# A change to a kernel

A Trainium2 kernel in raw Bass. Each change is traced through the code before it is run; then its result is given, and at the end why.

## The inputs

The reference program's inputs, by name, type and shape:

~~~text
x: float32 [4, 1024, 256]
ctx_768: float32 [4, 64, 192]
L0_xattn_Wq1: float32 [256, 1024]
L0_xattn_Wk1: float32 [256, 1024]
L0_xattn_Wv1: float32 [256, 1024]
L0_xattn_Wo1: float32 [1024, 256]
L0_xattn_bo1: float32 [256]
L0_xattn_Wq2: float32 [256, 1024]
L0_xattn_Wk2: float32 [192, 1024]
L0_xattn_Wv2: float32 [192, 1024]
L0_xattn_Wo2: float32 [1024, 256]
L0_xattn_bo2: float32 [256]
L0_xattn_Wp: float32 [256, 2048]
L0_xattn_bp: float32 [2048]
L0_xattn_W2: float32 [1024, 256]
L0_xattn_b2: float32 [256]
L0_xattn_g1: float32 [256]
L0_xattn_be1: float32 [256]
L0_xattn_g2: float32 [256]
L0_xattn_be2: float32 [256]
L0_xattn_g3: float32 [256]
L0_xattn_be3: float32 [256]
~~~

## The kernel

This version passes the check below. Parts that the changes do not touch are left out, as marked.

~~~python
from collections import namedtuple
from contextlib import ExitStack
import concourse.bass as bass
from concourse import mybir
from concourse.alu_op_type import AluOpType as ALU
F32 = mybir.dt.float32
F32R = mybir.dt.float32r
ACT = mybir.ActivationFunctionType
AX = mybir.AxisListType
PART = 128
BANK = 512
EPS = 1e-5
SEMAPHORES = """
# ... lines 14 to 18 left out
    scored attended acc_folded last_folded summed out1_product scored2 turned2 out2_product up_product down_product
    ctx_copied wq2T_in_v keys2_v ln_stats ln_agg ln_rstd ln_rows ln_negated hT_full_v hT_lo keys_changed split_lo first_queries_lo row_max max_in max_turned
    sum_totalled sum_inverted sum_inverse oT_scaled oT_hi oT_lo wo1_made_a wo1_lo wo1_stored wo1_lo_stored wo1_hi wo1_again wo1_last x1_added x2_added soft_max soft_sub soft_sum soft_inverse p2T_v gated u_lo y_added
# ... lines 22 to 28 left out
    def wait_ge(self, semaphore, value):
        if self.seen.get(semaphore.name, 0) < value:
            self.engine.wait_ge(semaphore, value)
            self.seen[semaphore.name] = value
def numbered(keys):
    return {key: i + 1 for i, key in enumerate(keys)}
def block_kernel(nc, x, ctx, Wq1, Wk1, Wv1, Wo1, bo1, Wq2, Wk2, Wv2, Wo2, bo2, Wp, bp, W2, b2,
# ... lines 36 to 47 left out
    TILES = N // PART
    CHUNKS = N // BANK
# ... lines 50 to 55 left out
    BC = PAIRS * CHUNKS
    NC = B * BC
    PRING = PAIRS + 1
    ARING = 2
    NT = B * TILES
    ROUNDS = NC * TILES
# ... lines 62 to 65 left out
    with stack:
        def sb(name, shape, dt=F32):
            return stack.enter_context(nc.sbuf_tensor(name, shape, dt))
        def ps(name, shape):
            return stack.enter_context(nc.psum_tensor(name, shape, F32))
        def overlay(*specs):
            with ExitStack() as scope:
                return [scope.enter_context(nc.sbuf_tensor(n, [PART, *shape], dt)) for n, shape, dt in specs]
        ident = sb("ident", [PART, PART])
        eps = sb("eps", [PART, 1])
        fetched = sb("fetched", [PART, B + 2])
        cols = sb("cols", [PART, 6, KT])
        bp_col = sb("bp_col", [PART, 2 * FT])
        rows = sb("rows", [PART, 3, DIM])
        xres = sb("xres", [PART, 2, TILES, DIM])
        hT = sb("hT", [PART, 2, KT, N], F32R)
        xn = sb("xn", [PART, TPC, DIM])
        stats = sb("stats", [PART, TPC, 6])
        mv1 = sb("mv1", [PART, TILES, 2])
        mv2 = sb("mv2", [PART, NT, 2])
        mv3 = sb("mv3", [PART, NT, 2])
        sd = sb("sd", [PART, NT])
        rs1 = sb("rs1", [PART, TILES])
        rs2 = sb("rs2", [PART, NT])
        rs3 = sb("rs3", [PART, NT])
        negmean = sb("negmean", [PART, TILES])
        nmax = sb("nmax", [PART, 2, TPC, CHUNKS])
        pick = sb("pick", [PART, PART], F32R)
        mask = sb("mask", [PART, TPC])
        SQUARE = 32
# ... lines 96 to 104 stand in the diff
            ("vT", [TILES, BANK], F32),
            ("acc", [ARING, 2, BANK], F32),
            ("shift", [BANK], F32R),
            ("qk1", [4 * N + BANK], F32R),
            ("sums", [2, BANK], F32),
            ("qk0", [4 * N + BANK], F32R),
            ("maxima_T", [PART], F32),
            ("raw_qk", [2, KT, PART], F32),
            ("wqk", [2, 2, 2, KT, PART], F32R),
            ("raw_v", [KT, BANK], F32),
            ("wv", [2, KT, BANK], F32R),
            ("wo1", [PAIRS, DIM], F32R))
        _, qk1_whole, _, qk0_whole = overlay(
            ("before_qk", [PRING * N + 3 * TILES * BANK + (2 * ARING + 1) * BANK], F32), ("qk1_whole", [4 * N + BANK], F32),
            ("sums_between", [2 * BANK], F32), ("qk0_whole", [4 * N + BANK], F32))
        PAIR = BANK // 2
        queries_whole = [tile[:, N:2 * N] for tile in (qk0_whole, qk1_whole)]
        keys_whole = [tile[:, 2 * N:3 * N].rearrange("p (c n) -> p c n", c=CHUNKS) for tile in (qk0_whole, qk1_whole)]
        queries1 = [tile[:, 0:2 * N].rearrange("p (w n) -> p w n", w=2) for tile in (qk0, qk1)]
        keys_lo = [tile[:, 2 * N:3 * N].rearrange("p (c n) -> p c n", c=CHUNKS) for tile in (qk0, qk1)]
        keys_hi = [tile[:, 3 * N:].rearrange("p (c n) -> p c n", c=CHUNKS) for tile in (qk0, qk1)]
        def key_part(P, w, r, jt):
            c, t = divmod(jt, TPC)
            start = t * PART if w else (t + 2) % TPC * PART
            return (keys_lo if w else keys_hi)[P % 2][r, c, start:start + PART]
        _, *places = overlay(("oT_kept", [PRING, N], F32),
                             *((f"oT_part{n}", [PAIRS, PART], F32R) for n in range(4)))
        oT_parts = (places[0:2], places[2:4])
# ... lines 133 to 136 left out
        _, wo1_in = overlay(
            ("kept_all", [(PRING + TILES) * N + TILES * BANK + (2 * ARING + 5) * BANK + 8 * N + PART
# ... lines 139 to 196 left out
        banks = {"S0a": SC[0][:, 0:BANK], "S0b": SC[0][:, BANK:], "S1a": SC[1][:, 0:BANK],
                 "S1b": SC[1][:, BANK:], "T0": FS[:, 0:BANK], "T1": FS[:, BANK:], "PV": PX[:, 0:BANK], "PJ": PX[:, BANK:]}
# ... lines 199 to 244 left out
            return ((s.ln_rows_a, TPC * rows_of_a[key]) if key in rows_of_a
                    else (s.ln_rows, TPC * rows_of_v[key]))
        def turned_by(key, k=KT - 1):
            return KT * turn_of[key] + k + 1
        def xf_loads(n):
            return n // 4 + (1 if n % 4 < CHUNKS else 0) - (1 if n >= NCH else 0)
        def weights_of(P):
            c = (P % PAIRS) * PART
            return slice(c, c + PART)
        CTX_BANKS = ("S0a", "S0b", "S1a", "S1b", "PV", "PJ")
        TURN_BANKS = ("T0", "T1", "PV", "PJ")
        WQ2_BANKS = ("PV", "PJ", "S1a", "S1b")
        def fold_banks(n):
            return CTX_BANKS[2 * n % 6], CTX_BANKS[2 * n % 6 + 1]
        PASS_BANKS = (("T0", "PV"), ("T1", "PJ"))
        PASS_PAIRS = (FS, PX)
        def next_part(C, n):
            return C, n // CHUNKS, n % CHUNKS
        def passed(C, t, half):
            return TILES * C + CHUNKS * t + half + 1
        def next_norm(b, c):
            return (1, CHUNKS * (b + 1) + c) if b + 1 < B else (2, c)
        def slot(C):
            P, c = divmod(C, CHUNKS)
            (b, n), D = divmod(C, BC), C // (4 * CHUNKS)
            jobs, between = [], []
            if n - BC + 4 in range(CHUNKS if b + 1 < B else 1):
                between += [("ln", next_norm(b, n - BC + 4), k) for k in range(KT)]
# ... lines 273 to 280 stand in the diff
                jobs += [("qk", after, 1 - c, "PV")]
            if after < B * PAIRS:
                jobs += [("qk", after, 3 - c, "PJ")]
            return jobs + [("out1", *tile, through[i % len(through)]) for i, tile in enumerate(out1_tiles(C))]
# ... lines 285 to 290 stand in the diff
        def ring_pieces(b):
            first = PAIRS * b % PRING
            m = min(PAIRS, PRING - first)
            return [(slice(first, first + m), slice(0, m))] + [(slice(0, PAIRS - m), slice(m, PAIRS))] * (m < PAIRS)
        def last_out1(i):
            return "S0a" if i == 3 else ("PJ", "PV")[(i + (i == 2)) % 2]
        def products_bank(C):
            return "S0a" if C + 3 < NC else "T0" if C + 2 < NC else "PV"
        LAST = range(3, TILES)
        def last_part(t):
            return TILES * (B - 1) + t - LAST[0] + 1
        def v_slot(D, jt):
            return jt
        @block.tensor
        def _(e):
            need = Waits(e)
            free = dict.fromkeys(banks, ((s.const, 0),))
            def bank_free(*names):
                for name in names:
                    for semaphore, value in free[name]:
                        need.wait_ge(semaphore, value)
            def turn_half(key, k, bank):
                need.wait_ge(*rows_there(key))
                need.wait_ge(s.const, 3)
                bank_free(bank)
                for j in range(TPC):
                    last = e.transpose(banks[bank][:, j * PART:(j + 1) * PART],
                                       xn[:, j, k * PART:(k + 1) * PART], ident[:, :])
                last.then_inc(s.ln_turned, 1)
                free[bank] = ((s.hT_lo, turned_by(key, k)),)
            def turn_norm(key, through=("T0", "T1")):
# ... lines 322 to 326 left out
            def rouse(n):
                need.wait_ge(s.const, 1)
                for _ in range(n):
                    e.matmul(banks["S1b"][0:DH, 0:DH], sums[:, 0, 0:DH], sums[:, 0, 0:DH], start=True, stop=True)
            def context_turn():
                for a in range(2):
                    for k, rows_k in ((0, PART), (1, CREST)):
# ... lines 334 to 339 left out
                        free[bank] = ((s.ctx_copied, 2 * a + k + 1),) + (((s.ctx_copied_a, a + 1),) if k else ())
            def context_products(g):
# ... lines 342 to 351 left out
                for n in range(4 * g, 4 * g + 4):
                    i, p = CTX_ORDER[n]
                    bank = CTX_BANKS[n % 6]
                    r = slice(n % 2 * CREST, (n % 2 + 1) * CREST)
# ... lines 356 to 358 left out
                    free[bank] = ((s.kv2_a, n + 1),)
            def turn_wq2():
                for k in range(KT):
                    for h in range(PAIRS // 4):
# ... lines 363 to 370 left out
                        free[bank] = ((s.wq2T_in_v if h else s.wq2T_in, k + 1),)
            def fold_keys(p):
# ... lines 373 to 376 left out
                for k in range(KT):
                    for head, bank in enumerate(fold_banks(p)):
                        r = slice(head * DH, (head + 1) * DH)
# ... lines 380 to 382 left out
                for semaphore, bank in zip((s.keys2_v, s.keys2_a), fold_banks(p)):
                    free[bank] = ((semaphore, p + 1),)
            def fold_values(n):
# ... lines 386 to 388 left out
                for o in range(2):
                    p = 2 * half + o
                    need.wait_ge(s.kv2_a, ctx_of[1, p])
                    for head, bank in enumerate(fold_banks(n % 2)):
                        r = slice(head * DH, (head + 1) * DH)
# ... lines 394 to 396 left out
                for head, bank in enumerate(fold_banks(n % 2)):
                    free[bank] = ((s.values2_a, 2 * n + head + 1),)
            def project_qk(P, u, bank="PJ"):
# ... lines 400 to 412 left out
                free[bank] = ((s.split_lo, keys_of[P, u]) if u < 2 else queries_rest((P, u)) if (P, u) in FIRST_QUERIES
                              else (s.queries_kept, queries_of[P, u] - len(FIRST_QUERIES)),)
            def project_v(D, jt, bank="PJ"):
# ... lines 416 to 423 left out
                free[bank] = ((s.v_copied, TILES * D + jt + 1),)
            def first_score(C, t, half, head):
                P, c = C // CHUNKS, C % CHUNKS
                bank = PASS_BANKS[head][half]
# ... lines 428 to 430 left out
                q0, r = c * BANK + t * PART, slice(head * DH, (head + 1) * DH)
# ... lines 432 to 434 left out
                last.then_inc(first_scored[head], 1)
                free[bank] = ((s.row_max, passed(C, t, half)),)
            def score(R, part, head):
                C, jt = R // TILES, R % TILES
                P, c = C // CHUNKS, C % CHUNKS
                bank, r = SC[R % 2][:, head * BANK:(head + 1) * BANK], slice(head * DH, (head + 1) * DH)
                fresh = jt % TPC < 2
                if part < len(TERMS):
                    need.wait_ge(s.queries_hi, queries_of[P, 2 + c])
                    need.wait_ge(*queries_rest((P, 2 + c)))
                    need.wait_ge(s.split_hi, keys_of[P, jt // TPC])
                    need.wait_ge(s.split_lo, keys_of[P, jt // TPC])
                    if part == 0:
                        bank_free(f"S{R % 2}" + "ab"[head])
                    h, w = TERMS[part]
                    last = e.matmul(bank, key_part(P, h, r, jt), queries1[P % 2][r, w, c * BANK:(c + 1) * BANK],
                                    start=(fresh and part == 0), stop=(not fresh and part == len(TERMS) - 1),
                                    skip_group_check=not fresh)
                elif fresh:
                    need.wait_ge(s.shift_in, C + 1)
                    need.wait_ge(s.const, 8)
                    last = e.matmul(bank, pick[r, :], shift[r, :], start=False, stop=True)
                if part == len(TERMS) - (0 if fresh else 1):
                    last.then_inc(s.scored, 1)
                    free[f"S{R % 2}" + "ab"[head]] = ((s.exponential, R + 1),)
            def attend(R):
                C, jt = R // TILES, R % TILES
                D, p = C // (4 * CHUNKS), C // CHUNKS % 4
                need.wait_ge(s.v_copied, TILES * D + jt + 1)
                need.wait_ge(s.exponential, R + 1)
                bank = products_bank(C)
                if jt == 0:
                    bank_free(bank)
                for head in range(2):
                    c0 = p * PART + head * DH
                    last = e.matmul(banks[bank][head * DH:(head + 1) * DH, :], vT[:, v_slot(D, jt), c0:c0 + DH],
                                    pT[:, jt, head, :], start=(jt == 0), stop=(jt == TILES - 1))
# ... lines 472 to 485 stand in the diff
                bank_free(bank)
                for p in range(PAIRS):
                    last = e.matmul(banks[bank][:, 0:DIM], oT[:, (PAIRS * b + p) % PRING, t * PART:(t + 1) * PART],
                                    wo1_in[:, p, :], start=(p == 0), stop=(p == PAIRS - 1))
                last.then_inc(s.out1_product, 1)
                free[bank] = ((s.x1_added, TILES * b + t + 1),)
            def out1_last(t, bank):
                b, parts = B - 1, (oT_last_hi, oT_last_lo)
                need.wait_ge(s.wo1_last, 32)
                need.wait_ge(s.oT_hi, last_part(t))
                bank_free(bank)
                for i, (o, w) in enumerate(TERMS):
                    need.wait_ge(s.oT_lo, last_part(t) if o else 0)
                    for p in range(PAIRS):
                        last = e.matmul(banks[bank][:, 0:DIM], parts[o][:, p, :], wo1_last[:, w, p, :],
                                        start=(i == p == 0), stop=(i == 2 and p == PAIRS - 1))
                last.then_inc(s.out1_product, 1)
                free[bank] = ((s.x1_added, TILES * b + t + 1),)
            def out1(b, t, bank):
                weights = (wo1_hi, wo1[:, :, :].rearrange("p q n -> p (q n)"))
                need.wait_ge(s.wo1_hi, 16 * (b + 1))
                need.wait_ge(s.wo1_lo, 4)
                need.wait_ge(s.oT_hi, TILES * b + t + 1)
                bank_free(bank)
                for i, (o, w) in enumerate(TERMS):
                    need.wait_ge(s.oT_lo, TILES * b + t + 1 if o else 0)
                    for p in range(PAIRS):
# ... lines 513 to 516 left out
                free[bank] = ((s.x1_added, TILES * b + t + 1),)
            def whole_array(jobs):
                for job in jobs:
# ... lines 520 to 523 left out
                    elif job[0] == "sum":
                        sum_quads(*job[1:])
# ... lines 526 to 529 left out
            def score2(i):
# ... lines 531 to 546 left out
                free[f"S{i % 2}a"] = ((s.exp2_first, i + 1),)
                free[f"S{i % 2}b"] = ((s.soft_sub, i + 1),)
            def turn2(i):
                for half in range(2):
# ... lines 551 to 558 left out
                    free[bank] = ((s.p2T_v, 2 * i + half + 1),)
            def out2(i):
                bank, j = ("PJ", "PV")[i % 2], i // TILES
# ... lines 562 to 573 left out
                free[bank] = ((s.x2_added, i + 1),)
            def ffn_up(c, f, halves=(1, 0)):
                i = c * FT + f
                q, o = f * 4 // FT, f % (FT // 4) * PART
                for which in halves:
# ... lines 579 to 588 left out
                    free[bank] = ((s.gelu if which else s.gated, i + 1),)
            def ffn_down(c, j):
                bank = ("PV", "PJ")[j % 2]
# ... lines 592 to 597 left out
                        last = e.matmul(banks[bank][:, 0:DIM], uT[c % 2][:, o, f, j * PART:(j + 1) * PART],
                                        w2[:, h, f, :], start=(i == f == 0), stop=(i == 2 and f == FT - 1))
                last.then_inc(s.down_product, 1)
                free[bank] = ((s.y_added, TPC * c + j + 1),)
            rouse(10)
            context_turn()
            rouse(4)
            for g in range(4):
                context_products(g)
                if g == 2:
                    turn_norm((1, 0))
            turn_wq2()
            turn_half((1, 1), 0, "T0")
            for p in range(PAIRS):
                if p == 5:
                    turn_half((1, 1), 1, "T1")
                fold_keys(p)
            for u, bank in zip((0, 2, 1), CTX_BANKS):
                project_qk(0, u, bank)
            for n in range(PAIRS // 2 * (B // 2)):
                fold_values(n)
                for head in range(2):
                    first_score(*next_part(0, n), head)
            for i in range(TILES):
                project_v(0, i, ("S0a", "S0b", "S1a", "S1b")[i % 4])
            project_qk(0, 3, "PJ")
            project_qk(1, 0, "S1a")
            project_qk(1, 2, "S1b")
# ... lines 626 to 632 stand in the diff
                    if C + 1 < NC:
                        for head in range(2):
                            first_score(*next_part(C + 1, jt), head)
                for jt in range(TILES):
                    attend(TILES * C + jt)
                whole_array(slot(C))
            for i in range(NT + 3):
                if i == NT + 2:
                    ffn_up(0, 0, (1,))
                if i >= NT:
                    out2(i - 3)
                if 0 <= i - 2 < NT:
                    turn2(i - 2)
                if i < NT:
                    score2(i)
                if i % TPC in (2, 3) and i // TPC + 1 < NCH:
                    turn_half((2, i // TPC + 1), i % TPC - 2, ("PJ", "PV")[i % 2])
                if 3 <= i < NT:
                    out2(i - 3)
                if i in LAST:
                    out1_last(i, last_out1(i))
# ... lines 654 to 660 stand in the diff
                for f in range(FT):
                    if c < NCH:
                        ffn_up(c, f, (1, 0) if c or f else (0,))
                    if f == 5 and c + 1 < NCH:
                        turn_norm((3, c + 1))
                    if c and f % 2 == 1:
                        ffn_down(c - 1, f // 2)
        @block.vector
        def _(e):
            need = Waits(e)
            def ln_stats(src, mv_of, key):
                n, slot = stat_of[key], stat_of[key] % TPC
                need.wait_ge(s.ln_agg, n - TPC if n > TPC else 0)
                e.bn_stats(stats[:, slot, :], src).then_inc(s.ln_stats, 1)
                need.wait_ge(s.ln_stats, n)
                e.bn_aggr(mv_of, stats[:, slot, :]).then_inc(s.ln_agg, 1)
            def stats1(b, t):
                if b == 0 and t < TPC:
                    need.wait_ge(s.x_first_loaded, 16)
                else:
                    need.wait_ge(x_loaded[b % 2], 16 * (b // 2 + 1))
                ln_stats(xres[:, b % 2, t, :], mv1[:, t, :], (1, TILES * b + t))
            def ln_inverse(rs, root):
                need.wait_ge(s.ln_root, root_of[root])
                e.reciprocal(rs, sd[:, 0:rs.shape[-1]]).then_inc(s.ln_rstd, 1)
            def negate_means(mv, b):
                need.wait_ge(s.ln_turned, KT * CHUNKS * b)
                e.tensor_scalar(negmean[:, :], mv, -1.0, None, ALU.mult).then_inc(s.ln_negated, 1)
# ... lines 689 to 706 left out
            def turn_half(key, k, bank):
                hi, lo = (hT[:, w, k, key[1] % 2 * BANK:(key[1] % 2 + 1) * BANK] for w in range(2))
                need.wait_ge(s.hT_hi, turned_by(key, k))
                if (key, k) in full_v:
                    need.wait_ge(s.cols_loaded, 64)
                    which = key[0] - 1
                    e.tensor_scalar(banks[bank], banks[bank], cols[:, 2 * which, k:k + 1],
                                    cols[:, 2 * which + 1, k:k + 1], ALU.mult, ALU.add).then_inc(s.hT_full_v, 1)
# ... lines 715 to 718 left out
            def turn_norm(key, through=("T0", "T1")):
# ... lines 720 to 750 left out
                                ALU.subtract).then_inc(s.split_lo, 1)
            def split_first_queries(P, u, bank):
                span = slice((u - 2) * BANK, (u - 1) * BANK)
                need.wait_ge(s.queries_hi, queries_of[P, u])
                hi, lo = (queries1[P % 2][:, w, span] for w in range(2))
                e.scalar_tensor_tensor(lo, banks[bank], SCALE, hi.bitcast(F32), ALU.mult, ALU.subtract
                                       ).then_inc(s.first_queries_lo, 1)
            def split_qk(P, u, bank="PJ"):
                (change_keys if u < 2 else split_first_queries)(P, u, bank)
            def row_max(C, t, half):
                need.wait_ge(s.max_in, C)
                for head in range(2):
                    need.wait_ge(first_scored[head], passed(C, t, half))
                e.tensor_reduce(nmax[:, :, t, half], PASS_PAIRS[half][:, :].rearrange("p (h n) -> p h n", h=2), AX.X, ALU.max,
                                negate=True).then_inc(s.row_max, 1)
            def gather_max(C):
                need.wait_ge(s.row_max, passed(C, TPC - 1, CHUNKS - 1))
                need.wait_ge(s.max_turned, C)
                need.wait_ge(s.maxima_zeroed, 1)
                e.tensor_reduce(maxima[:, :, 0:TPC], nmax[:, :, :, :], AX.X, ALU.min).then_inc(s.max_in, 1)
            def turn_max(C):
                need.wait_ge(s.max_in, C + 1)
                need.wait_ge(s.const, 8)
                need.wait_ge(s.shift_in, C)
                for head in range(2):
                    for q in range(0, PART, SQUARE):
                        last = e.transpose(maxima_T[head * DH:head * DH + SQUARE, q:q + SQUARE],
                                           maxima[q:q + SQUARE, head, :])
# ... lines 779 to 805 stand in the diff
                e.tensor_tensor(lo, wo1_in[:, 2 * q:2 * q + 2, :], hi.bitcast(F32), ALU.subtract).then_inc(s.wo1_lo, 1)
            def out1(b, t, bank="PJ"):
                need.wait_ge(s.out1_product, TILES * b + t + 1)
                need.wait_ge(s.bias_added, bias_of[1, TILES * b + t])
                e.tensor_tensor(xres[:, b % 2, t, :], banks[bank][:, 0:DIM], xres[:, b % 2, t, :], ALU.add
                                ).then_inc(s.x1_added, 1)
                need.wait_ge(s.x1_added, TILES * b + t + 1)
                ln_stats(xres[:, b % 2, t, :], mv2[:, TILES * b + t, :], (2, TILES * b + t))
            def whole_array(jobs):
                for job in jobs:
                    if job[0] == "qk" and job[2] < 2:
                        change_keys(*job[1:])
                    elif job[0] == "sum":
                        invert_sums(*job[1:])
                    elif job[0] == "out1":
                        out1(*job[1:])
                    elif job[0] == "ln":
                        turn_half(*job[1:])
            def split_keys(k, half):
                hi, lo = (keys_hl[0][:, w, k, half * BANK:(half + 1) * BANK] for w in range(2))
                need.wait_ge(s.keys2_hi, k + 1)
                last = e.tensor_tensor(lo, lo.bitcast(F32), hi.bitcast(F32), ALU.subtract)
                if half:
                    last.then_inc(s.keys2_lo_v, 1)
            def soften2(i):
                P3 = probs[i % 3][:, :].rearrange("p (h m) -> p h m", h=HEADS)
                need.wait_ge(s.exp2, i + 1)
                e.tensor_reduce(lsum2[:, i % 2, HA:], P3[:, HA:], AX.X, ALU.add).then_inc(s.soft_sum, 1)
                need.wait_ge(s.soft_sum, i + 1)
                need.wait_ge(s.scaled2, max(i - 1, 0))
                e.reciprocal(rsum2[:, i % 2, :], lsum2[:, i % 2, :]).then_inc(s.soft_inverse, 1)
            def exponential2(i):
# ... lines 838 to 844 left out
                e.tensor_reduce(nm, s3, AX.X, ALU.max, negate=True).then_inc(s.soft_max, 1)
                if i % TPC in (2, 3) and i // TPC + 1 < NCH:
                    turn_half((2, i // TPC + 1), i % TPC - 2, ("PJ", "PV")[i % 2])
                need.wait_ge(s.soft_max, i + 1)
                need.wait_ge(s.turned2, 2 * (i - 2) if i >= 3 else 0)
                need.wait_ge(s.shift_in, NC)
                e.tensor_tensor(P3[:, HB:], s3[:, HB:], nm[:, HB:].unsqueeze(2).to_broadcast([PART, HB, M]), ALU.add
                                ).then_inc(s.soft_sub, 1)
            def turn2(i):
                need.wait_ge(s.attended, ROUNDS)
                need.wait_ge(s.acc_folded, NC)
# ... lines 856 to 860 left out
            def out2(i):
# ... lines 862 to 864 left out
                e.tensor_tensor(rows_of, banks[("PJ", "PV")[i % 2]][:, 0:DIM], rows_of, ALU.add
# ... lines 866 to 868 left out
            def ffn_up(c, f):
# ... lines 870 to 874 left out
                e.scalar_tensor_tensor(u_full[:, i % 3, :], banks[("S0b", "S1b")[f % 2]], bp_col[:, f:f + 1],
                                       gate[:, i % 4, :], ALU.add, ALU.mult).then_inc(s.gated, 1)
# ... lines 877 to 881 left out
            def ffn_down(c, j):
                need.wait_ge(s.down_product, TPC * c + j + 1)
                need.wait_ge(s.bias3_added, c + 1)
                e.tensor_tensor(xf[:, c % 4, j, :], banks[("PV", "PJ")[j % 2]][:, 0:DIM], xf[:, c % 4, j, :],
                                ALU.add).then_inc(s.y_added, 1)
# ... lines 887 to 893 left out
            turn_half((1, 0), 0, "T0")
# ... lines 895 to 897 left out
            for p in range(PAIRS):
                fold_keys(p)
                if p == 1:
                    turn_half((1, 0), 1, "T1")
# ... lines 902 to 908 left out
            split_qk(0, 3, "PJ")
            split_qk(1, 0, "S1a")
            split_qk(1, 2, "S1b")
            for C in range(NC):
                b, n = divmod(C, BC)
                if C + 1 < NC:
                    for i in range(TILES):
                        row_max(*next_part(C + 1, i))
                    gather_max(C + 1)
                    turn_max(C + 1)
                if C + 1 < NC:
                    fold_last(C)
                if C == NC - 1:
                    split_keys(0, 0)
                    split_keys(0, 1)
                    split_keys(1, 0)
                if 1 <= C <= 4:
                    split_wo1(C - 1)
                if C:
                    fold_sums(C - 1)
                if b + 1 < B and 5 <= n < 5 + TILES // 2:
                    stats1(b + 1, 2 * (n - 5))
                    stats1(b + 1, 2 * (n - 5) + 1)
                if n == BC - 6:
                    if b + 1 < B:
                        ln_inverse(rs1[:, :], (1, b + 1))
                        negate_means(mv1[:, :, 0], b + 1)
                    else:
                        ln_inverse(rs2[:, 0:NT - TILES], (2, 0))
# ... lines 938 to 944 stand in the diff
                    fold_last(NC - 1)
                    fold_sums(NC - 1)
                if 0 <= i - 1 < NT:
                    soften2(i - 1)
                if i >= NT:
                    out2(i - 3)
                if 0 <= i - 2 < NT:
                    turn2(i - 2)
                if i < NT:
                    exponential2(i)
                if 3 <= i < NT:
                    out2(i - 3)
                if i in (TPC + 1, 2 * TPC + 1):
                    c = i // TPC + 1
                    ln_inverse(rs2[:, NT - TILES + i - TPC - 1:NT - TILES + i - 1], (2, B - 3 + c))
                    norm2(c, range(TPC))
# ... lines 961 to 967 stand in the diff
                    ln_inverse(rs3[:, 0:NT - TILES], (3, 0))
                if i in (NT - 2, NT - 1):
                    norm3(0, (2 * (i - NT + 2), 2 * (i - NT + 2) + 1))
                if i == NT:
                    turn_norm((3, 0), ("S0a", "S0b"))
            ln_inverse(rs3[:, NT - TILES:], (3, 1))
            for c in range(NCH + 1):
                for f in range(FT):
                    if c < NCH:
                        ffn_up(c, f)
                    if f == 3 and c + 1 < NCH:
                        norm3(c + 1)
                    if f == 5 and c + 1 < NCH:
                        turn_norm((3, c + 1))
                    if c and f % 2 == 1:
                        ffn_down(c - 1, f // 2)
        @block.scalar
        def _(e):
            need = Waits(e)
            def ln_root(var, root, stat):
                need.wait_ge(s.ln_agg, stat_of[stat])
                need.wait_ge(s.const, 4)
                need.wait_ge(s.ln_rstd, root_of[root] - 1)
                e.activation(sd[:, 0:var.shape[-1]], var, ACT.Sqrt, bias=eps[:, 0:1]).then_inc(s.ln_root, 1)
            def norm_rows(key, src, rs, t0):
                need.wait_ge(s.ln_negated, key[1] // CHUNKS if key[0] == 1 else B)
                need.wait_ge(s.ln_rstd, root_of[key[0], key[1] // CHUNKS])
                need.wait_ge(s.ln_turned, KT * turn_of[key])
# ... lines 996 to 1037 left out
            def turn_norm(key, through=("T0", "T1")):
# ... lines 1039 to 1062 left out
            def fold_values(n):
# ... lines 1064 to 1066 left out
                for head, bank in enumerate(fold_banks(n % 2)):
                    e.copy(values2[:, b2, 2 * half:2 * half + 2, head, :],
                           banks[bank].rearrange("p (o n) -> p o n", o=2)).then_inc(s.values2_a, 1)
            def split_qk(P, u, bank="PJ"):
# ... lines 1071 to 1073 left out
                if u >= 2:
                    span = slice((u - 2) * BANK, (u - 1) * BANK)
# ... lines 1076 to 1087 left out
            def round_queries(P, u):
                span = slice((u - 2) * BANK, (u - 1) * BANK)
                need.wait_ge(s.queries_kept, queries_of[P, u] - len(FIRST_QUERIES))
                e.copy(queries1[P % 2][:, 0, span], queries_whole[P % 2][:, span]).then_inc(s.queries_hi, 1)
            def copy_v(D, jt, bank="PJ"):
# ... lines 1093 to 1098 left out
            def exponential(R):
# ... lines 1100 to 1102 left out
                if R >= TILES:
                    need.wait_ge(s.attended, R - TILES + 1)
                    need.wait_ge(s.probs_added, ADDS * (R // TILES - 1) + min(max(jt, 1), ADDS))
                    if jt == TILES - 1:
                        need.wait_ge(s.last_folded, R // TILES)
                e.activation(pT[:, jt].rearrange("p h n -> p (h n)"), SC[R % 2][:, :], ACT.Exp
# ... lines 1109 to 1131 left out
            def split_oT(C, b, t):
                j = t % TPC
                need.wait_ge(s.oT_scaled, BC * (b + 1) - (1 if t < TPC else 0))
# ... lines 1135 to 1142 left out
            def split_last(t):
                b = B - 1
                need.wait_ge(s.oT_scaled, BC * B - (1 if t < TPC else 0))
                need.wait_ge(s.out1_product, TILES * b + (t if t > LAST[0] else 0))
                need.wait_ge(s.acc_folded, NC)
# ... lines 1148 to 1150 left out
            def whole_array(jobs):
                for job in jobs:
# ... lines 1153 to 1168 left out
            def exponential2(i):
# ... lines 1170 to 1175 left out
                need.wait_ge(s.shift_in, NC)
# ... lines 1177 to 1205 left out
            for n in range(2 * PAIRS):
# ... lines 1207 to 1209 left out
                if n == 11:
                    turn_half((1, 0), 0, "T0")
                    ln_root(mv1[:, TPC:, 1], (1, B), (1, TILES - 1))
            turn_wq2()
            turn_half((1, 0), 1, "T1")
            for p in range(PAIRS):
                if p == 2:
                    turn_half((1, 1), 0, "T0")
                if p == 6:
                    turn_half((1, 1), 1, "T1")
# ... lines 1220 to 1229 left out
            split_qk(0, 3, "PJ")
            split_qk(1, 0, "S1a")
            split_qk(1, 2, "S1b")
            for C in range(NC):
# ... lines 1234 to 1245 left out
                if C == NC - 2:
# ... lines 1247 to 1252 left out
                if C + 1 < NC:
# ... lines 1254 to 1260 left out
            for i in range(NT + 3):
                if 0 <= i - 2 < NT:
                    turn2(i - 2)
                if i % TPC in (2, 3) and i // TPC + 1 < NCH:
                    turn_half((2, i // TPC + 1), i % TPC - 2, ("PJ", "PV")[i % 2])
# ... lines 1266 to 1288 left out
        def _(e):
# ... lines 1290 to 1308 left out
            def add_bias1(i):
                b, t0 = i // CHUNKS, i % CHUNKS * TPC
                for t in range(t0, t0 + TPC):
                    need.wait_ge(*rows_there((1, i)))
                    need.wait_ge(s.rows_loaded, 48)
                    e.tensor_tensor(xres[:, b % 2, t, :], xres[:, b % 2, t, :], rows[:, 0, :], ALU.add
                                    ).then_inc(s.bias_added, 1)
            def add_bias2(i, slots):
                for j in slots:
                    need.wait_ge(*rows_there((2, i)))
                    e.tensor_tensor(xf[:, i % 4, j, :], xf[:, i % 4, j, :], rows[:, 1, :], ALU.add
                                    ).then_inc(s.bias_added, 1)
            def add_bias3(i):
                need.wait_ge(*rows_there((3, i)))
                need.wait_ge(s.rows_loaded, 48)
                e.tensor_tensor(xf[:, i % 4], xf[:, i % 4], rows[:, 2:3, :].to_broadcast([PART, TPC, DIM]), ALU.add
                                ).then_inc(s.bias3_added, 1)
            def split_queries(P, u):
                span = slice((u - 2) * BANK, (u - 1) * BANK)
                need.wait_ge(s.queries_hi, queries_of[P, u])
                e.tensor_tensor(queries1[P % 2][:, 1, span], queries_whole[P % 2][:, span],
                                queries1[P % 2][:, 0, span].bitcast(F32), ALU.subtract).then_inc(s.queries_lo, 1)
            def add_probs(R):
                C, jt = R // TILES, R % TILES
                total = acc[:, C % ARING]
                need.wait_ge(s.exponential, R + 1)
                if jt == 1:
                    need.wait_ge(s.acc_folded, C - ARING + 1 if C >= ARING else 0)
                    e.tensor_tensor(total, pT[:, jt - 1], pT[:, jt], ALU.add).then_inc(s.probs_added, 1)
                else:
                    need.wait_ge(s.probs_added, ADDS * C + jt - 1)
# ... lines 1340 to 1346 stand in the diff
                j = t % TPC
                hi, lo = oT_parts[t % 2]
                need.wait_ge(s.oT_hi, TILES * b + t + 1)
                if j < 2:
                    need.wait_ge(s.attended, TILES * C + 2 * j + 2)
                    need.wait_ge(s.probs_added, ADDS * C + 2 * j + 1)
                else:
                    need.wait_ge(s.out1_product, TILES * b + t - 1)
                for there, pairs in ring_pieces(b):
                    last = e.tensor_tensor(lo[:, pairs, :], oT[:, there, t * PART:(t + 1) * PART],
                                           hi[:, pairs, :].bitcast(F32), ALU.subtract)
                last.then_inc(s.oT_lo, 1)
            def split_last(t):
                b = B - 1
                need.wait_ge(s.oT_hi, last_part(t))
                need.wait_ge(s.out1_product, TILES * b + (t if t > LAST[0] else 0))
                need.wait_ge(s.acc_folded, NC)
                for there, pairs in ring_pieces(b):
                    last = e.tensor_tensor(oT_last_lo[:, pairs, :], oT[:, there, t * PART:(t + 1) * PART],
                                           oT_last_hi[:, pairs, :].bitcast(F32), ALU.subtract)
                last.then_inc(s.oT_lo, 1)
            def scale2(i):
                P3 = probs[i % 3][:, :].rearrange("p (h m) -> p h m", h=HEADS)
                need.wait_ge(s.soft_inverse, i + 1)
                e.tensor_tensor(P3, P3, rsum2[:, i % 2, :].unsqueeze(2).to_broadcast([PART, HEADS, M]), ALU.mult
                                ).then_inc(s.scaled2, 1)
            def split_keys(j, k, half):
                hi, lo = (keys_hl[j % 2][:, w, k, half * BANK:(half + 1) * BANK] for w in range(2))
# ... lines 1375 to 1382 left out
            def split_ffn(n):
# ... lines 1384 to 1386 left out
                if n % 2:
                    part = slice(q * f4, (q + 1) * f4)
# ... lines 1389 to 1392 left out
            e.memset(sums[:, 0, 0:DH], 1.0).then_inc(s.const, 1)
# ... lines 1394 to 1404 left out
            e.tensor_tensor(mask[:, :], ident[:, 0:TPC], ident[:, DH:DH + TPC], ALU.add).then_inc(s.mask_made, 1)
            e.memset(maxima[:, :, :], 0.0).then_inc(s.maxima_zeroed, 1)
            e.tensor_tensor(quads[:, 0:SQUARE], ident[:, 0:SQUARE], ident[:, SQUARE:2 * SQUARE], ALU.add
                            ).then_inc(s.quads_made, 1)
            for q in (2, 3):
                need.wait_ge(s.quads_made, q - 1)
                e.tensor_tensor(quads[:, 0:SQUARE], quads[:, 0:SQUARE], ident[:, q * SQUARE:(q + 1) * SQUARE], ALU.add
                                ).then_inc(s.quads_made, 1)
            need.wait_ge(s.quads_made, 3)
            e.tensor_copy(quads[:, SQUARE:].rearrange("p (q n) -> p q n", n=SQUARE),
                          quads[:, 0:SQUARE].unsqueeze(1).to_broadcast([PART, 3, SQUARE])).then_inc(s.quads_made, 1)
# ... lines 1416 to 1422 left out
            for C in range(NC):
# ... lines 1424 to 1432 left out
                for jt in range(1, TILES):
# ... lines 1434 to 1438 left out
                    if C == NC - 1 and jt in (2, 4):
# ... lines 1440 to 1442 left out
            for i in range(NT + 3):
                if i == 3:
                    scale_oT(NC - 1)
# ... lines 1446 to 1463 left out
        def _(e):
# ... lines 1465 to 1467 left out
            def load_x_first(c):
                t = slice(c * TPC, (c + 1) * TPC)
# ... lines 1470 to 1498 left out
            def load_values2(j):
# ... lines 1500 to 1502 left out
                for head in range(2):
                    e.dma_start(values[j % 2][1][head * DH:(head + 1) * DH, :, :].bitcast(F32),
                                values2_dram[half * M:(half + 1) * M, b2, :, head, :]).then_inc(s.values2_loaded, 16)
# ... lines 1506 to 1512 left out
            for i, w in enumerate((Wk2, Wv2)):
                for half in range(2):
                    part = slice(half * INNER // 2, (half + 1) * INNER // 2)
                    rest = slice(half * INNER // 4, (half + 1) * INNER // 4)
# ... lines 1517 to 1532 left out
            for i, v in enumerate((bo1, bo2, b2)):
                e.dma_start(rows[:, i, :], v.rearrange("(a n) -> a n", a=1).to_broadcast([PART, DIM])
# ... lines 1535 to 1584 left out
            need.wait_ge(s.shift_in, NC)
# ... lines 1586 to 1588 left out
            for w, parts in enumerate((wo1_dram, wo1_lo_dram)):
                e.dma_start(wo1_last[:, w].bitcast(F32).rearrange("p q n -> p (q n)"), parts).then_inc(s.wo1_last, 16)
            need.wait_ge(s.probs_added, ADDS * NC)
            need.wait_ge(s.last_folded, NC)
# ... lines 1593 to 1613 left out
            for i in range(NCH):
                b, t0 = ORDER[FORDER[i] // CHUNKS], FORDER[i] % CHUNKS * TPC
                pieces = [slice(0, TPC)] if i + 1 < NCH else [slice(j, j + 1) for j in range(TPC)]
# ... lines 1617 to 1647 left out
~~~

## The check

Each version is built for the chip and then run in the instruction-level simulator with its race detector on. The run must end, and the outputs must be finite and agree with the reference within bounds. A version can fail by a data race, a semaphore race, a deadlock, NaN or inf, wrong values, a read of memory that it has not written, or a refusal by the build. The simulator fills memory that was never written with NaN and refuses most reads of bytes that still belong to an earlier tile. The race detector takes semaphore waits and drains, with what follows from them, as order. Queue order serves between TensorE's matmuls and transposes, except in the row-tile case below; on another engine it does not order a compute instruction's write after an earlier compute instruction's read, whatever the distance. It also counts as data races, when nothing orders them, two engines on one PSUM bank and 32-partition quadrant, reads included; two matmuls from different row tiles of one tiling mode into one bank and quadrant; and two Pool instructions in which different Q7 cores both read or both write the same 16 partitions, the cores being counted from each operand's start partition. A wait on an engine's compute instruction covers its earlier compute instructions. Most reads of SBUF or PSUM bytes last written under another tensor's name are refused, padding included.

## Change 1, to the kernel above

~~~diff
--- before.py
+++ after.py
@@ -96,9 +96,9 @@
         maxima = sb("maxima", [PART, 2, SQUARE])
         QB = BANK // SQUARE
         quads = sb("quads", [PART, PART])
-        folded = sb("folded", [PART, 3, 2 * QB])
-        totals = sb("totals", [PART, 2 * QB])
-        rsum = sb("rsum", [PART, QB])
+        folded = sb("folded", [PART, 3, CHUNKS, 2 * QB])
+        totals = sb("totals", [PART, CHUNKS, 2 * QB])
+        rsum = sb("rsum", [PART, CHUNKS, QB])
         (oT, pT, vT, acc, shift, qk1, sums, qk0, maxima_T, raw_qk, wqk, raw_v, wv, wo1) = overlay(
             ("oT", [PRING, N], F32),
             ("pT", [TILES, 2, BANK], F32),
@@ -273,8 +273,8 @@
             if C % (4 * CHUNKS) == 4 * CHUNKS - 1 and D + 1 < GROUPS:
                 between += [("v", D + 1, jt) for jt in range(TILES)]
             through = ("S1b", "S0b", "S1a")
-            if 1 <= C < NC - 1:
-                jobs += [("sum", C - 1, "T1")]
+            if C and c == 0:
+                jobs += [("sum", range(C - CHUNKS, C), "T1")]
             jobs += [(*job, through[i % len(through)]) for i, job in enumerate(between)]
             after = P + 1 + c
             if after < B * PAIRS:
@@ -285,6 +285,8 @@
         def queries_unit(C):
             P, c = divmod(C, CHUNKS)
             return [(P + 1 + c, 3 - c)] if C >= 0 and P + 1 + c < B * PAIRS else []
+        def sum_of(C):
+            return C // CHUNKS + 1 if C < NC - CHUNKS else NC // CHUNKS + C % CHUNKS
         def out1_tiles(C):
             b, n = divmod(C, BC)
             return [(b - 1, TPC * (n - 1) + t) for t in range(TPC)] if b and n in (1, 2) else []
@@ -472,14 +474,16 @@
                 last.then_inc(s.attended, 1)
                 if jt == TILES - 1:
                     free[bank] = ((s.oT_written, C + 1),)
-            def sum_quads(C, bank):
-                need.wait_ge(s.acc_folded, C + 1)
-                need.wait_ge(s.last_folded, C + 1)
+            def sum_quads(chunks, bank):
+                first, n = chunks[0] % CHUNKS, len(chunks)
+                need.wait_ge(s.acc_folded, chunks[-1] + 1)
+                need.wait_ge(s.last_folded, chunks[-1] + 1)
                 need.wait_ge(s.quads_made, 4)
                 bank_free(bank)
-                both = folded[:, 0:2] if C % 2 == 0 else folded[:, 0:3:2]
-                e.matmul(banks[bank][:, 0:4 * QB], quads[:, :], both, start=True, stop=True).then_inc(s.summed, 1)
-                free[bank] = ((s.sum_totalled, C + 1),)
+                parts = slice(0, 2) if chunks[0] // CHUNKS % 2 == 0 else slice(0, 3, 2)
+                e.matmul(banks[bank][:, 0:n * 4 * QB], quads[:, :], folded[:, parts, first:first + n, :], start=True, stop=True
+                         ).then_inc(s.summed, 1)
+                free[bank] = ((s.sum_totalled, sum_of(chunks[0])),)
             def out1_whole(b, t, bank):
                 need.wait_ge(s.oT_scaled, BC * (b + 1) - (1 if t < TPC else 0))
                 need.wait_ge(s.wo1_again, 16)
@@ -626,7 +630,7 @@
             for C in range(NC):
                 for jt in range(TILES):
                     if C == NC - 1 and jt == TILES - 2:
-                        sum_quads(C - 1, "T0")
+                        sum_quads([C - 1], "T0")
                     for part in range(len(TERMS) + (jt % TPC < 2)):
                         for head in range(2):
                             score(TILES * C + jt, part, head)
@@ -654,7 +658,7 @@
                 elif i < TILES:
                     out1_whole(B - 1, i, last_out1(i))
                 if i == 1:
-                    sum_quads(NC - 1, "PJ")
+                    sum_quads([NC - 1], "PJ")
                 if i == NT:
                     turn_norm((3, 0), ("S0a", "S0b"))
             for c in range(NCH + 1):
@@ -779,27 +783,30 @@
                 last.then_inc(s.max_turned, 1)
             def fold_last(C):
                 need.wait_ge(s.exponential, TILES * (C + 1))
-                need.wait_ge(s.summed, C - 1 if C > 1 else 0)
-                e.tensor_reduce(folded[:, 1 + C % 2], pT[:, TILES - 1].rearrange("p h (b n) -> p (h b) n", n=SQUARE), AX.X,
+                need.wait_ge(s.summed, sum_of(C - 2 * CHUNKS) if C >= 2 * CHUNKS else 0)
+                e.tensor_reduce(folded[:, 1 + C // CHUNKS % 2, C % CHUNKS], pT[:, TILES - 1].rearrange("p h (b n) -> p (h b) n", n=SQUARE), AX.X,
                                 ALU.add, apply_transpose=True).then_inc(s.last_folded, 1)
             def fold_sums(C):
                 need.wait_ge(s.probs_added, ADDS * (C + 1))
-                need.wait_ge(s.summed, C)
-                e.tensor_reduce(folded[:, 0], acc[:, C % ARING].rearrange("p h (b n) -> p (h b) n", n=SQUARE), AX.X, ALU.add,
+                need.wait_ge(s.summed, sum_of(C - CHUNKS) if C >= CHUNKS else 0)
+                e.tensor_reduce(folded[:, 0, C % CHUNKS], acc[:, C % ARING].rearrange("p h (b n) -> p (h b) n", n=SQUARE), AX.X, ALU.add,
                                 apply_transpose=True).then_inc(s.acc_folded, 1)
-            def invert_sums(C, bank):
-                need.wait_ge(s.summed, C + 1)
-                e.tensor_reduce(totals[:, :], banks[bank][:, 0:4 * QB].rearrange("p (w q) -> p q w", w=2), AX.X, ALU.add
+            def invert_sums(chunks, bank):
+                first, n = chunks[0] % CHUNKS, len(chunks)
+                need.wait_ge(s.summed, sum_of(chunks[0]))
+                e.tensor_reduce(totals[:, 0:n, :].rearrange("p c q -> p (c q)"),
+                                banks[bank][:, 0:n * 4 * QB].rearrange("p (w q) -> p q w", w=2), AX.X, ALU.add
                                 ).then_inc(s.sum_totalled, 1)
-                need.wait_ge(s.sum_totalled, C + 1)
+                need.wait_ge(s.sum_totalled, sum_of(chunks[0]))
                 for head in range(2):
                     r = slice(head * DH, (head + 1) * DH)
-                    last = e.reciprocal(rsum[r, :], totals[r, head * QB:(head + 1) * QB])
+                    last = e.reciprocal(rsum[r, 0:n, :], totals[r, 0:n, head * QB:(head + 1) * QB])
                 last.then_inc(s.sum_inverted, 1)
-                need.wait_ge(s.sum_inverted, C + 1)
-                need.wait_ge(s.oT_scaled, max(C - 1, 0))
-                e.transpose(sums[:, C % 2, :].rearrange("p (b n) -> p b n", n=SQUARE),
-                            rsum[:, :].unsqueeze(2).to_broadcast([PART, QB, SQUARE])).then_inc(s.sum_inverse, 1)
+                need.wait_ge(s.sum_inverted, sum_of(chunks[0]))
+                need.wait_ge(s.oT_scaled, max(chunks[-1] - 1, 0))
+                e.transpose(sums[:, first:first + n, :].rearrange("p c (b n) -> p (c b) n", n=SQUARE),
+                            rsum[:, 0:n, :].rearrange("p c q -> p (c q)").unsqueeze(2).to_broadcast(
+                                [PART, n * QB, SQUARE])).then_inc(s.sum_inverse, 1)
             def split_wo1(q):
                 hi, lo = (w[:, 2 * q:2 * q + 2, :] for w in (wo1_made, wo1))
                 need.wait_ge(s.wo1_made_a, q + 1)
@@ -938,7 +945,7 @@
                         negate_means(mv2[:, TILES * ORDER[0]:TILES * (ORDER[0] + 1), 0], b + 1)
                 if C == NC - 1:
                     split_keys(1, 1)
-                    invert_sums(C - 1, "T0")
+                    invert_sums([C - 1], "T0")
                 whole_array(slot(C))
             for i in range(NT + 3):
                 if i == 1:
@@ -961,7 +968,7 @@
                 if i < TILES:
                     out1(B - 1, i, last_out1(i))
                 if i == 1:
-                    invert_sums(NC - 1, "PJ")
+                    invert_sums([NC - 1], "PJ")
                 if i % TPC in (0, 1) and 2 * CHUNKS <= i // TPC + 1 < NCH:
                     norm2(i // TPC + 1, (2 * (i % TPC), 2 * (i % TPC) + 1))
                 if i == NT - 4:
@@ -1340,7 +1347,7 @@
                     e.tensor_tensor(total, total, pT[:, jt], ALU.add).then_inc(s.probs_added, 1)
             def scale_oT(C):
                 there = oT[:, C // CHUNKS % PRING, C % CHUNKS * BANK:(C % CHUNKS + 1) * BANK]
-                need.wait_ge(s.sum_inverse, C + 1)
+                need.wait_ge(s.sum_inverse, sum_of(C))
                 need.wait_ge(s.oT_written, C + 1)
                 e.tensor_tensor(there, there, sums[:, C % 2, :], ALU.mult).then_inc(s.oT_scaled, 1)
             def split_oT(C, b, t):
~~~

### Trace

1. The hunks, in order.
- Buffers: `folded` becomes [128,3,CHUNKS,2·QB], `totals` [128,CHUNKS,2·QB], `rsum` [128,CHUNKS,QB].
- `slot`: one "sum" job for two chunks when `C and c == 0`, bank T1.
- `sum_of(C)`: new count for `summed`, `sum_totalled`, `sum_inverted`, `sum_inverse`.
- `sum_quads`: takes a list; reads `folded[:, parts, first:first+n, :]`, writes n·4·QB columns.
- The two tail `sum_quads` calls become one-element lists (T0, PJ).
- `fold_last`, `fold_sums`: new slots and new waits on `summed`.
- `invert_sums`: n chunks at once, writes `sums[:, first:first+n]`.
- The two tail `invert_sums` calls follow.
- `scale_oT`: waits `sum_of(C)`.

2. Constants. `key[1] % 2` picks the half of `hT`, and `queries1` has two spans, so CHUNKS=2, N=1024, TILES=8, TPC=4; QB=16. The prologue makes first scores `next_part(0, n)` for `PAIRS // 2 * (B // 2)` values of n, which must be TILES. With PAIRS=8 that gives B=4, BC=16, NC=64. The parity argument below needs only CHUNKS=2 and even NC.

3. Does `sum_of` match the sequence of increments? The jobs run at C=2,4,…,62 with chunks (0,1),(2,3),…,(60,61): 31 sums. `sum_of(0)=sum_of(1)=1`; `sum_of(30)=16`; `sum_of(60)=sum_of(61)=31`. Then `[62]` gives 32+0=32 and `[63]` gives 32+1=33. There are exactly two single sums, in that order. Each sum increments `summed`, `sum_totalled`, `sum_inverted` and `sum_inverse` once. The counts agree.

4. Do the shapes and the order agree? For n=2 the moving operand is [128,2,2,32], 128 values, against `0:128` of the bank; one matmul within one bank. The output order is (w, c, h·b). The reduction views it as `(w q)` with w=2, so q=64 covers (c, h·b), and `totals[:, 0:2, :]` flattened has 64. The reciprocals take `totals[r, 0:n, head*QB:…]`, [64,n,16], into `rsum[r, 0:n, :]`, the same shape. For n=1 it is 64 columns, q=32, row 0 of `totals` and `rsum`. The transpose output `p c (b n) -> p (c b) n` merges because the chunk step 512 equals 16·32; its input is [128, n·16, 32]. Values land at `sums[:, C % 2]`, which `scale_oT` reads. For `[63]`, `first`=1 writes `sums[:, 1:2]`; right.

5. Does the parity of the last-tile slot agree? `fold_last` writes `1 + C // CHUNKS % 2`. `sum_quads` takes slots 0,1 when `chunks[0] // CHUNKS` is even, else 0,2. Chunks 2,3 use slot 2, chunks 4,5 slot 1. Chunks 62,63 have 31, odd, slot 2 in both. Every part read has been written: the sum waits `acc_folded` and `last_folded` at `chunks[-1] + 1`, covering the earlier chunk too.

6. Can a fold overwrite data not yet summed? `fold_sums(C)` rewrites `folded[:, 0, C % 2]`, last read by the sum holding C−2, and waits `sum_of(C - CHUNKS)`. For C=2 that is 1; for C=62 and 63 it is 31. `fold_last(C)` reuses the slot of C−4 and waits `sum_of(C - 4)`: C=4 gives 1, C=63 gives 30. `fold_last(C)` for even C runs before the sum of (C−2,C−1), but it has the other slot. The sum of `[62]` beside the folds of 63 touches other chunk columns, and `invert_sums([62])` has already made VectorE wait `summed` 32 before them. Nothing is left open.

7. Can those waits form a cycle? VectorE does `fold_sums(C)` in iteration C+1. The sum it awaits is issued in slot C (C even) or C−1 (C odd). `fold_last(C)` awaits a sum issued no later than slot C−2. Both are earlier in each queue. Slot C's sum for (C−2,C−1) needs `fold_sums(C-1)`, executed in iteration C before `whole_array`. For the tail, `[62]` at C=63, jt=6 needs `fold_sums(62)`, which needs sum 31, issued in slot 62. No cycle.

8. VectorE reuse of its scratch. The new write of `totals` follows reciprocals that the earlier `need.wait_ge(s.sum_inverted, …)` covered. The new reciprocals overwrite `rsum`, read by the previous transpose; the wait on `sum_totalled` is for a later VectorE instruction, and such a wait covers its earlier ones. Reading `rsum` in the transpose follows `sum_inverted`, raised by the last reciprocal. Ordered.

9. Can the transpose overwrite `sums` still in use? Both halves are written for (C−2,C−1); the old readers are `scale_oT(C-4)` and `scale_oT(C-3)`. The wait `oT_scaled >= chunks[-1] - 1 = C-2` means chunks through C−3 are scaled. For `[62]` it is 61, so chunk 60, reader of half 0, is done; chunk 61 may still read half 1, which is not written. For `[63]` it is 62, so chunk 61 is done.

10. The bank. T1 also holds `first_score` of head 1, half 0. `bank_free` waits `row_max` before the sum, and `free[bank]` then names `sum_totalled` at `sum_of(chunks[0])`, after VectorE's read. The odd slots, which now have no sum, leave T1's earlier entry standing. No PSUM overlap between engines follows.

11. Does the later inverse of even chunks stop the Pool? Chunk E even, up to 60, was inverted in slot E+1 and is now inverted in slot E+2; the other chunks keep their place. The calls of `scale_oT` inside the Pool's C loop are left out. If `scale_oT(C-2)` stands in iteration C, then for even C it waits for slot C. That needs attends of C, whose `exponential` needs `probs_added` only of C−1, and `fold_sums(C-1)`, likewise. "sum" is the first job in the slot, so no circle arises there. For odd C before the last chunk, a call of chunk C−1 before the last add of C would block, since slot C+1 needs those adds; the printed lines do not show such a call.

12. Consumers of the delayed scales: `split_oT` with t<TPC needs `oT_scaled` 16b−1, chunk 16b−2. Its tiles belong to slot 16b+1, while that chunk's inverse comes in slot 16b. Tiles of slot 16b+2 need chunk 16b−1, also inverted in slot 16b. Both come earlier. The tail scale of chunk 63 is at `i == 3`, after the sum at `i == 1`.

13. Space: 384+128+64=576 bytes more per partition. The remaining allocations are partly left out, so the total cannot be formed. All new operands are SBUF or PSUM at legal engines; the matmul has three free dimensions, within the 4-D operand pattern the Trainium skill gives in its SBUF page.

14. Weighing: counts, slots, layouts and reuse waits agree through both single-chunk tails. The riskiest new access is the two-half transpose into `sums`, closed by `need.wait_ge(s.oT_scaled, max(chunks[-1] - 1, 0))`. What remains is the unseen place of `scale_oT` on the Pool queue, where a hang is possible but nothing printed leads to one. The forecast is a pass.

Verdict before the run: it passes the check (chance of passing: 77 in 100).

### Result

The version passed the check.

## Why change 1 passed

A near version deadlocked:

~~~text
DeadlockException: Deadlock detected!
simulate(): machine quiescent with 16 timeline(s) still parked — deadlock:
  Core 0: PE waits for DVE, DVE waits for PE.
  Core 0: PE is stuck at I-744 (EventSemaphore, just before k
~~~

From that version to this one:

~~~diff
--- before.py
+++ after.py
@@ -97,5 +97,5 @@
         QB = BANK // SQUARE
         quads = sb("quads", [PART, PART])
-        folded = sb("folded", [PART, 2, CHUNKS, 2 * QB])
+        folded = sb("folded", [PART, 3, CHUNKS, 2 * QB])
         totals = sb("totals", [PART, CHUNKS, 2 * QB])
         rsum = sb("rsum", [PART, CHUNKS, QB])
@@ -481,5 +481,6 @@
                 need.wait_ge(s.quads_made, 4)
                 bank_free(bank)
-                e.matmul(banks[bank][:, 0:n * 4 * QB], quads[:, :], folded[:, :, first:first + n, :], start=True, stop=True
+                parts = slice(0, 2) if chunks[0] // CHUNKS % 2 == 0 else slice(0, 3, 2)
+                e.matmul(banks[bank][:, 0:n * 4 * QB], quads[:, :], folded[:, parts, first:first + n, :], start=True, stop=True
                          ).then_inc(s.summed, 1)
                 free[bank] = ((s.sum_totalled, sum_of(chunks[0])),)
@@ -783,6 +784,6 @@
             def fold_last(C):
                 need.wait_ge(s.exponential, TILES * (C + 1))
-                need.wait_ge(s.summed, sum_of(C - CHUNKS) if C >= CHUNKS else 0)
-                e.tensor_reduce(folded[:, 1, C % CHUNKS], pT[:, TILES - 1].rearrange("p h (b n) -> p (h b) n", n=SQUARE), AX.X,
+                need.wait_ge(s.summed, sum_of(C - 2 * CHUNKS) if C >= 2 * CHUNKS else 0)
+                e.tensor_reduce(folded[:, 1 + C // CHUNKS % 2, C % CHUNKS], pT[:, TILES - 1].rearrange("p h (b n) -> p (h b) n", n=SQUARE), AX.X,
                                 ALU.add, apply_transpose=True).then_inc(s.last_folded, 1)
             def fold_sums(C):
~~~

The most breakable place is `fold_last`. In iteration C, VectorE issues `fold_last(C)` before `fold_sums(C - 1)`, while the sum of chunks C−2 and C−1 on TensorE waits `need.wait_ge(s.acc_folded, chunks[-1] + 1)`, which that `fold_sums` raises.

The near version kept one last-tile part and waited `sum_of(C - CHUNKS)`. At C=2, `fold_last(2)` needs `summed` 1, the sum of chunks 0 and 1. That sum needs `acc_folded` 2 from `fold_sums(1)`, queued behind `fold_last(2)` on VectorE. The message says the same: "PE waits for DVE, DVE waits for PE". PE's parked wait is likely the `acc_folded` one, as no semaphore is printed.

This version gives alternate pairs of chunks parts 1 and 2 and waits `sum_of(C - 2 * CHUNKS) if C >= 2 * CHUNKS else 0`. `fold_last(2)` waits for no sum; `fold_last(4)` waits `summed` 1, issued in slot 2 after `fold_sums(1)`. The `parts` slice makes the matmul read the matching part.

The rule comes from the code: a wait early in one engine's program must not need a later instruction of that program. A chip would be expected to hang on the near version; not run.

The trace in hindsight. The forecast was right. Step 7 decided it: `fold_last(C)` awaits a sum issued no later than slot C−2, and step 6 shows that its slot is free by then, with steps 3 and 5 supplying counts and parity. Recounted: 31 paired sums, then 32 and 33; `fold_last(63)` waits 30; 576 bytes more per partition. Step 2 fixed B partly by inference. Step 11 rested on the unprinted calls of `scale_oT`; the pass settles that their place on the Pool queue does not block. It also settles the space doubt of step 13, whose total could not be formed.

To carry over. When a per-chunk reduction is batched over several chunks, check each buffer-reuse wait against the producer's own program order: if the awaited batch needs a later instruction of the waiting engine, the two deadlock; one cure is to issue that instruction before the wait, another is to give that buffer another slot and a correspondingly older wait.
